# A change to a kernel

A Trainium2 kernel in raw Bass. Each change is traced through the code before it is run; then its result is given, and at the end why.

## The inputs

From the reference program:

~~~python
kernel_name = 'mk_seq_preln_d2_jaxref_r8_522aa0'
~~~

The reference program's inputs, by name, type and shape:

~~~text
L0_attn_encodings: float32 [32, 256, 128]
L0_attn_attn_W: float32 [128, 384]
L0_attn_attn_b: float32 [384]
L0_attn_out_W: float32 [128, 128]
L0_attn_out_b: float32 [128]
L0_ffn_gate: float32 [128, 8]
L0_ffn_W1: float32 [8, 128, 256]
L0_ffn_b1: float32 [8, 256]
L0_ffn_W2: float32 [8, 256, 128]
L0_ffn_b2: float32 [8, 128]
L1_attn_qkv_w: float32 [128, 384]
L1_attn_qkv_b: float32 [384]
L1_attn_out_w: float32 [128, 128]
L1_attn_out_b: float32 [128]
L1_ffn_gate_kernel: float32 [128, 8]
L1_ffn_w0_kernel: float32 [8, 128, 256]
L1_ffn_w1_kernel: float32 [8, 128, 256]
L1_ffn_wo_kernel: float32 [8, 256, 128]
~~~

## The kernel

This version passes the check below. Parts that the changes do not touch are left out, as marked.

~~~python
from contextlib import ExitStack
import concourse.bass as bass
from concourse import mybir
ALU = mybir.AluOpType
ACT = mybir.ActivationFunctionType
AX = mybir.AxisListType
F32 = mybir.dt.float32
F32R = mybir.dt.float32r
BF16 = mybir.dt.bfloat16
U32 = mybir.dt.uint32
I32 = mybir.dt.int32
P = 128
D = 128
SEQ = 256
TILES = SEQ // P
HEADS = 16
HD = D // HEADS
GROUPS = 4
SLOTS = HEADS // GROUPS
EXPERTS = 8
HID = 256
CHUNKS = HID // P
EPS = 1e-5
SCALE = float(HD) ** -0.5
FILL = -10000.0
FLOOR = -FILL / SCALE
NEG = -1e30
RING = 3
VG, VC = 137, 32
VW = GROUPS * VG
ATTN_SLOTS = 12
UNITS = 3 * GROUPS
PICKS = 2
GRANULE = 256
TOKENS = 32 * SEQ
EARLY = 26
GRANULES = 72
GRANULES_A = -((8 * 255 - EARLY * 512) // GRANULE)
GRANULES_B = GRANULES - GRANULES_A
UNROLL = 12
STRIDE = GRANULE + TOKENS
ROW = D + 2
SPILL = EXPERTS * STRIDE
TURN_AT = ({(3, 4): 0, (3, 8): 1, (4, 1): 2, (4, 4): 3, (4, 7): 4, (4, 10): 5, (5, 1): 6, (5, 4): 7, (5, 7): 8, (5, 10): 9,
# ... lines 45 to 47 left out
LAST_STATIC = 17
FILL_AT = 19
STOP = 60
ADD_AT = {69: 0, 70: 1, 72: 2, 74: 3, 75: 4, 76: 5}
EARLY_DONE = (EARLY * 512 + 8 * 255) // GRANULE
RAMP_AT = {(0, 8): 68, (0, 9): 69, (0, 10): 70, (0, 11): 71, (1, 1): 72, (1, 3): 73, (1, 6): 74, (1, 7): 75, (1, 9): 76}
class Batch:
    def __init__(self, least, loop, count, unroll=RING):
        self.exists = least >= 0 and least < count
        self.past = least >= count
        self.least = min(least, count - 1) if loop is None else least
        self.number = self.least if loop is None else loop * unroll + least
        self.ring = self.least % RING
        self.turn = self.least // RING if loop is None else loop * (unroll // RING) + least // RING
        self.pair = self.least % 2
        self.six = self.least % UNROLL
        self.sixth = self.least // UNROLL if loop is None else loop + least // UNROLL
def pipeline(eng, count, deepest, slots, work, also=None, unroll=RING, done=0, static=0, stop=None, until=None, begin=None):
    stop = stop or count
    first = max(deepest, static)
    while (stop - first) % unroll:
        first += 1
    for i in range(done, first):
        for slot in range(slots):
            work(lambda back, i=i: Batch(i - back, None, count, unroll), slot)
            if begin:
                begin(i, slot)
    with eng.Fori(0, (stop - first) // unroll) as loop:
        for u in range(unroll):
            for slot in range(slots):
                work(lambda back, u=u: Batch(first + u - back, loop, count, unroll), slot)
    for i in range(stop, until or count + deepest):
        for slot in range(slots):
            work(lambda back, i=i: Batch(i - back, None, count, unroll), slot)
            if also:
                also(i, slot)
def run(eng, count, blocks, last):
    for layer, (attention, prepare, table, feed_forward) in enumerate(blocks):
        turns = TURN_AT[layer]
        def with_attention(i, slot):
            step = i - count - layer
            if step == 2 and slot >= 9:
                for k in range(3 * (slot - 9), min(3 * (slot - 8), EXPERTS)):
                    prepare(0, k)
            if layer and step == 3 and slot >= 8:
                for k in range(2 * (slot - 8), 2 * (slot - 7)):
                    prepare(1, k)
            table(step, slot)
            if (step, slot) in turns:
                feed_forward(lambda back: Batch(turns[(step, slot)] - back, None, GRANULES, UNROLL), 0)
        def shifted(at, slot):
            attention(at, slot)
        def after_combine(at, slot):
            attention(lambda back: at(back + 1), slot, at(0))
        def with_experts(i, slot):
            if layer and i in ADD_AT:
                last(ADD_AT[i])
        def with_last_experts(i, slot):
            if (i, slot) in RAMP_AT:
                blocks[0][3](lambda back: Batch(RAMP_AT[(i, slot)] - back, None, GRANULES, UNROLL), 0)
        pipeline(eng, count, 8 + layer, ATTN_SLOTS, after_combine if layer else shifted, with_attention, begin=with_last_experts if layer else None)
        pipeline(eng, GRANULES, 8, 1, feed_forward, with_experts, unroll=UNROLL, done=len(turns), static=LAST_STATIC + 1, stop=STOP, until=None if layer else min(RAMP_AT.values()))
    for part in range(len(ADD_AT), count // 4):
        last(part)
def build(nc, w, x_dram, out_dram):
    BATCHES = x_dram.shape[0]
    with ExitStack() as ctx:
        def sb(name, shape, dt=F32):
            return ctx.enter_context(nc.sbuf_tensor(name, shape, dt))
        def sem(name):
            return ctx.enter_context(nc.semaphore(name))
        X = sb("X", [P, BATCHES * TILES, D])
        kz = sb("kz", [P, RING, HEADS, SEQ], F32R)
        q_stack = sb("q_stack", [P, RING, GROUPS, SEQ], F32R)
        halves = sb("halves", [P, RING, 4, SEQ], F32R)
        probs = sb("probs", [P, GROUPS, SLOTS, 3 * P])
        v_pad = sb("v_pad", [P, RING, TILES, VW])
        xn = sb("xn", [P, TILES, D])
# ... lines 126 to 138 left out
        c_fill = sb("c_fill", [P, RING, TILES, HEADS])
        c_u = sb("c_u", [P, RING, TILES * SLOTS, GROUPS, HD + 1])
        o_rows = sb("o_rows", [P, 2, SEQ])
        o_sum = sb("o_sum", [P, TILES * SLOTS, GROUPS, HD + 1])
        o_rden = sb("o_rden", [P, TILES * SLOTS * GROUPS])
        o_norm = sb("o_norm", [P, TILES, D])
        o_t = sb("o_t", [P, SEQ])
# ... lines 146 to 191 left out
        q_flat = q_stack[:, :, :, :].rearrange("p a b c -> p (a b c)")
        k_flat = halves[:, :, :, :].rearrange("p a b c -> p (a b c)")
        s_flat = up_part[:, :, :].rearrange("p e h -> p (e h)")
        z_flat = kz[:, :, :, :].rearrange("p a b c -> p (a b c)")
        p_flat = probs[:, :, :, :].rearrange("p a b c -> p (a b c)")
        d_flat = w_down[:, :, :, :].rearrange("p e c d -> p (e c d)")
        b_up_flat = b_up[:, :, :].rearrange("p e c -> p (e c)")
        def region(at, *shape):
            n = 1
            for a in shape:
                n *= a
            names = "abc"[:len(shape)]
            return p_flat[:, at:at + n].rearrange("p (" + " ".join(names) + ") -> p " + " ".join(names), **{k: a for k, a in zip(names, shape)})
# ... lines 205 to 213 left out
        def space(flat, at, *shape):
            n = 1
            for a in shape:
                n *= a
            return flat[:, at:at + n] if len(shape) == 1 else flat[:, at:at + n].rearrange("p (a b) -> p a b", a=shape[0])
        rows_dram = nc.dram_tensor("rows_dram", [SPILL + GRANULE, ROW], F32, kind="Internal").ap()
        back_dram = nc.dram_tensor("back_dram", [PICKS * TOKENS, D], F32, kind="Internal").ap()
        back_view = [back_dram[s * TOKENS:(s + 1) * TOKENS, :].rearrange("(p n) d -> p n d", p=P) for s in range(PICKS)]
        def turned_hi(b):
            return halves[:, RING - 1, b.pair, :]
        def turned_lo(b):
            return halves[:, RING - 1, 2 + b.pair, :]
        def up_flat(k, part):
            return (q_flat[:, SEQ * GROUPS:], s_flat)[part]
        def wide_ups(b, k):
            first, second = BW[b.pair]
            return ps[:, first:second + 1, k * HID:(k + 1) * HID]
        def both_ups(part):
            return z_flat[:, part * 2 * EXPERTS * HID:(part + 1) * 2 * EXPERTS * HID]
        def up_w(layer, k, part, e):
            if layer:
                return both_ups(part)[:, (2 * e + k) * HID:(2 * e + k + 1) * HID]
            return up_flat(k, part)[:, e * HID:(e + 1) * HID]
        def up_raw(k, e):
            return (raw_b if k else raw_up)[:, e, :]
        ps = ctx.enter_context(nc.psum_tensor("ps", [P, 8, 512], F32))
        BS, BT, BO, BA, BR = (0, 1, 6), (2, 3), 4, 5, 7
        BU, BH, BX, BY = ((2, 3), (4, 1)), 0, 6, (1, 7)
        BW, BHS = ((2, 3), (0, 1)), (BH, 4)
        LG, PO = slice(SEQ, SEQ + 16), slice(496, 512)
        names = """ln_mv rstd_ok xn_ok t_ps xt_hi_ok xt_lo_ok qk_ps qk_hi_ok qk_lo_ok
            v_ps v_ok s_ps s_max m_ok mt_ps m_rep st_ps p_exp p_sel pv_ok o_rows_ok ot_ps o_norm_ok
            t2_ps o_t_ok y_ps x_ok u_ps c_ok cu_ok os_ok b_ok st_ok ag_ok nm_ok rd_ok""".split()
        S = {n: sem("a_" + n) for n in names + ["r_ok"]}
        rnames = """shift_ok xn_ok t_ps rt_ok lg_ps lg_ok top_ok pick_ok pick_f_ok hot_ok taken_ok next_ok
            odds_ok sum_ok id_ok g_ok tail_ok pos_ps place_ok row_ok""".split()
        R = {n: sem("r_" + n) for n in rnames}
        fnames = "t_ps xh_ok xl_ok up_ps silu_ok h_ok ht_ps ht_ok y_ps raw_ok y_ok".split()
        F = {n: sem("f_" + n) for n in fnames}
        rows_sent = [sem(f"rows_sent{r}") for r in range(RING)]
        written = [sem(f"written{r}") for r in range(RING)]
        xs_in = [sem(f"xs_in{r}") for r in range(UNROLL)]
        y_in, combined, filled, b_in = sem("y_in"), sem("combined"), sem("filled"), sem("b_in")
        count_ps, table_ok, tab, spare_ok, lanes_ok = sem("count_ps"), sem("table_ok"), sem("tab"), sem("spare_ok"), sem("lanes_ok")
        taken_zero, starts_ok, spare_zero = sem("taken_zero"), sem("starts_ok"), sem("spare_zero")
        last_in = [sem(f"last_in{r}") for r in range(4)]
        last_a, last_ok, y_first = sem("last_a"), sem("last_ok"), sem("y_first")
        stacks_in = [sem(f"stacks_in{r}") for r in range(RING)]
        x_first, x_rest = sem("x_first"), sem("x_rest")
        w_attn = [sem("w_attn0"), sem("w_attn1")]
        w_raw_in = [sem("w_raw_in0"), sem("w_raw_in1")]
        w_gate_in, w_ffn_in, w_split = sem("w_gate_in"), sem("w_ffn_in"), sem("w_split")
        up_in, up2_in, up_hi, up_split = sem("up_in"), sem("up2_in"), sem("up_hi"), sem("up_split")
        masks_ok, consts_dve, kz_ok = sem("masks_ok"), sem("consts_dve"), sem("kz_ok")
        kz_zero, causal_ok, no_floor = sem("kz_zero"), sem("causal_ok"), sem("no_floor")
        b_v_wide, b_v_ps, b_out_ok = sem("b_v_wide"), sem("b_v_ps"), sem("b_out_ok")
        dve_chain, pool_chain = sem("dve_chain"), sem("pool_chain")
        pool_passed, dve_passed, sp_passed = sem("pool_passed"), sem("dve_passed"), sem("sp_passed")
        stored = sem("stored")
        block = ctx.enter_context(nc.Block())
        def after(eng, s, b, per, count, base):
            if b.exists:
                eng.wait_ge(s, b.number * per + (base * per + count))
            elif b.past:
                eng.wait_ge(s, b.number * per + (base * per + per))
        STACK_DMAS = 3 * SLOTS + 3
        def stacks_done(eng, b, layer):
            if b.exists:
                eng.wait_ge(stacks_in[b.ring], (b.turn + (layer * TURNS[b.ring] + 1)) * (16 * STACK_DMAS))
        def after_norms(eng, s, first, second, layer):
            done = layer * (BATCHES + LAG) + 1
            if first.exists:
                eng.wait_ge(s, first.number + done)
            elif second.exists:
                eng.wait_ge(s, second.number + LAG + done)
            else:
                eng.wait_ge(s, first.number + done)
        def tiles(b):
            return X[:, bass.ds(b.number * TILES, TILES), :]
        def one_tile(b, t):
            return X[:, b.number * TILES + t, :]
        def v_view(r, kt, n):
            return v_pad[:, r, kt, :].rearrange("p (g x) -> p g x", g=GROUPS)[:, :, 0:SLOTS * VC]\
                .rearrange("p g (c y) -> p g c y", c=SLOTS)[:, :, :, 0:n]
        TURNS = [(BATCHES - r + RING - 1) // RING for r in range(RING)]
        FIRST = 4
        X_PARTS = ((4, 8), (8, 16), (16, 24), (24, BATCHES))
        TAB = (20, 20)
        LAG = 5
        def turns_before(b, layer):
            return b.turn + layer * TURNS[b.ring]
        def xs_turn(b, layer):
            return b.sixth + layer * ((GRANULES - b.six + UNROLL - 1) // UNROLL)
        def granule_turn(b, layer):
            return b.turn + layer * (GRANULES // RING)
        x_view = x_dram.rearrange("b (t p) d -> p (b t) d", p=P)
        out_view = out_dram.rearrange("b (t p) d -> p (b t) d", p=P)
        @block.sync
        def _(sp):
            sp.dma_start(X[:, 0:FIRST * TILES, :], x_view[:, 0:FIRST * TILES, :]).then_inc(x_first, 16)
            for layer in range(2):
                sp.dma_start(w_raw[:, layer, :, :], w["qkv_w"][layer]).then_inc(w_raw_in[layer], 16)
                sp.dma_start(b_qk[:, layer, :], w["qk_b"][layer]).then_inc(w_attn[layer], 16)
                sp.dma_start(b_v[:, layer:layer + 1], w["v_b"][layer]).then_inc(w_attn[layer], 16)
                sp.dma_start(w_out[:, layer, :], w["out_w"][layer]).then_inc(w_attn[layer], 16)
                sp.dma_start(b_out[:, layer, :], w["out_b"][layer].partition_broadcast(P)).then_inc(w_attn[layer], 16)
            for layer in range(2):
                sp.dma_start(gate_raw[:, layer, :], w["gate"][layer]).then_inc(w_gate_in, 16)
            sp.dma_start(b_up[:, :, :], w["b1"]).then_inc(w_gate_in, 16)
            def load_up(dst, up, signal):
                sp.dma_start(dst[:, :, :], up.rearrange("e d h -> d e h")).then_inc(signal, 16)
            def load_down(layer):
                sp.dma_start(w_down[:, :, :, :], w["down"][layer].rearrange("e (c p) d -> p e c d", p=P)).then_inc(w_ffn_in, 16)
            def load_later(step):
                if step < len(X_PARTS):
                    part = slice(X_PARTS[step][0] * TILES, X_PARTS[step][1] * TILES)
                    sp.dma_start(X[:, part, :], x_view[:, part, :]).then_inc(x_rest, 16)
                if step == len(X_PARTS):
                    sp.wait_ge(w_split, 2)
                    load_up(raw_up, w["up"][0][0], up_in)
                    load_down(0)
            def early_rows_written(layer):
                for r in range(RING):
                    sp.wait_ge(written[r], 32 * ((GRANULES // RING) * layer + (EARLY_DONE - r + RING - 1) // RING))
            def sp_queries(b, part):
                sp.dma_start(q_stack[32 * part:32 * part + 32, b.ring, :, :].bitcast(F32), halves[:, b.ring, 2 * (part == 1), :].bitcast(F32))\
                  .then_inc(stacks_in[b.ring], 16)
            for layer in range(2):
                base = layer * BATCHES
                def step(at, slot):
                    b = at(0)
                    if layer and b.exists:
                        if b.least == 0:
                            early_rows_written(0)
                        if b.least == RING:
                            sp.wait_ge(F["raw_ok"], GRANULES)
                            load_up(raw_up, w["up"][1][0], up_in)
                            sp.wait_ge(F["y_ps"], GRANULES)
                            load_down(1)
                            for r in range(RING):
                                sp.wait_ge(written[r], 32 * (GRANULES // RING))
                        after(sp, combined, at(1), 1, 1, 0)
                        sp.sem_inc(sp_passed)
                        if b.least == 0:
                            sp.wait_ge(table_ok, 1)
                        for s in range(PICKS):
                            sp.dma_start(y_back[:, s, :, :], back_view[s][:, bass.ds(b.number * TILES, TILES), :]).then_inc(y_in, 16)
                    b = at(layer)
                    at_ring = at(RING + layer)
                    if b.exists:
                        after(sp, S["qk_hi_ok"], b, 1, 1, base)
                        after(sp, S["st_ps"], at_ring, UNITS, UNITS, base)
                        if layer == 0 and b.least < RING:
                            sp.wait_ge(kz_zero, b.least + 1)
                        if layer and b.least == 1:
                            sp.wait_ge(F["up_ps"], GRANULES)
                        for part in (0, 1, 2):
                            if part == 2:
                                sp_queries(b, 0)
                                sp_queries(b, 2)
                                after(sp, S["qk_lo_ok"], b, 1, 1, base)
                                sp_queries(b, 1)
                            for c in range(SLOTS):
                                row = 32 * part + HD * c
                                dst = kz[row:row + HD, b.ring, :, :].rearrange("p (g c) t -> p g c t", c=SLOTS)[:, :, c, :]
                                sp.dma_start(dst.bitcast(F32), halves[32 * c:32 * c + 32, b.ring, 1 + 2 * (part == 2), :].bitcast(F32))\
                                  .then_inc(stacks_in[b.ring], 16)
                        if layer == 0 and b.least <= len(X_PARTS):
                            load_later(b.least)
                pipeline(sp, BATCHES, 4 + layer, 1, step)
                sp.wait_ge(S["pv_ok"], BATCHES * GROUPS * (layer + 1))
                if layer:
                    sp.dma_start(raw_b, w["up"][1][1].rearrange("e d h -> d e h")).then_inc(up2_in, 16)
                sp.wait_ge(table_ok, 2 * layer + 1)
                for r in range(RING):
                    sp.wait_ge(rows_sent[r], 64 * (TURNS[r] * layer + (EARLY - r + RING - 1) // RING))
                def granule(at, slot):
                    b = at(0)
                    if b.exists:
                        back = at(UNROLL)
                        if layer == 0 and b.least == 4:
                            sp.wait_ge(up_split, EXPERTS)
                            sp.dma_start(b_down, w["b2"].rearrange("e d -> (e d)").partition_broadcast(P)).then_inc(b_in, 16)
                        if b.least == FILL_AT + 4:
                            for r in range(RING):
                                sp.wait_ge(rows_sent[r], 64 * TURNS[r] * (layer + 1))
                            sp.wait_ge(filled, 16 * (1 + EXPERTS * (layer + 1)))
                            sp.wait_ge(table_ok, 2 * layer + 2)
                        if back.exists:
                            sp.wait_ge(written[back.ring], (granule_turn(back, layer) + 1) * 32)
                            sp.sem_inc(sp_passed)
                            after(sp, F["t_ps"], back, 1, 1, layer * GRANULES)
                            sp.sem_inc(sp_passed)
                        base_row = sp.value_load(tables[0:1, 0, bass.ds(b.number, 1)], min_val=0, max_val=SPILL)
                        sp.dma_start(xs[:, b.six, :, :], rows_dram[bass.ds(base_row, GRANULE), :].rearrange("(p t) c -> p t c", t=TILES)).then_inc(xs_in[b.six], 16)
                        if b.least in range(FILL_AT, FILL_AT + 4):
                            if b.least == FILL_AT:
                                sp.wait_ge(spare_ok, layer + 1)
                                if layer == 0:
                                    sp.dma_start(rows_dram[SPILL:SPILL + GRANULE, :].rearrange("(p t) c -> p t c", t=TILES), spare[:, :, :]).then_inc(filled, 16)
                                sp.wait_ge(starts_ok, layer + 1)
                            for k in (2 * (b.least - FILL_AT), 2 * (b.least - FILL_AT) + 1):
                                at_row = sp.value_load(starts[0:1, k:k + 1], min_val=0, max_val=SPILL)
                                sp.dma_start(rows_dram[bass.ds(at_row, GRANULE), :].rearrange("(p t) c -> p t c", t=TILES), spare[:, :, :]).then_inc(filled, 16)
                pipeline(sp, GRANULES, UNROLL, 1, granule, unroll=UNROLL, static=LAST_STATIC + 1)
            def load_results(i):
                for s in range(PICKS):
                    sp.dma_start(back4[i % 4][:, s, :, :], back_view[s][:, i * 4 * TILES:(i + 1) * 4 * TILES, :]).then_inc(last_in[i % 4], 16)
            def store_rows(i):
                sp.wait_ge(last_ok, i + 1)
                sp.dma_start(out_view[:, i * 4 * TILES:(i + 1) * 4 * TILES, :], X[:, i * 4 * TILES:(i + 1) * 4 * TILES, :]).then_inc(stored, 16)
# ... lines 425 to 439 left out
        def _(pool):
            done = [0]
            def link(ins):
                done[0] += 1
                ins.then_inc(pool_chain, 1)
                pool.wait_ge(pool_chain, done[0])
            nc.gpsimd.memset(kz[0:96, 0, :, :].bitcast(F32), 0.0).then_inc(kz_zero, 1)
            nc.gpsimd.memset(minus_half[:, :, :], -0.5)
            link(nc.gpsimd.memset(ident[:, :], 0.0))
# ... lines 449 to 481 left out
            def parts(layer):
                base = layer * BATCHES
                def rstd_of(b, late):
                    after_norms(pool, S["ln_mv"], b, late, layer)
                    nc.gpsimd.tensor_tensor(rstd[:, :, :], var_eps[:, :, :], minus_half[:, :, :], ALU.pow).then_inc(S["r_ok"], 1)
                    if b.exists:
                        after_norms(pool, S["r_ok"], b, late, layer)
                        pool.sem_inc(pool_passed)
                        for t in range(TILES):
                            ins = nc.gpsimd.tensor_scalar(x_shift[:, t:t + 1], mv[:, 0, t, 0:1], -1.0, rstd[:, 0, t:t + 1], ALU.mult, ALU.mult)
                        ins.then_inc(S["rstd_ok"], 1)
                    if late.exists:
                        if not b.exists:
                            after_norms(pool, S["r_ok"], b, late, layer)
                            pool.sem_inc(pool_passed)
                        for t in range(TILES):
                            ins = nc.gpsimd.tensor_scalar(row_shift[:, t:t + 1], mv[:, 1, t, 0:1], -1.0, rstd[:, 1, t:t + 1], ALU.mult, ALU.mult)
                        ins.then_inc(R["shift_ok"], 1)
                def row_ids(b):
                    after(pool, R["xn_ok"], b, 1, 1, base)
                    pool.sem_inc(pool_passed)
                    number = x_row[:, b.ring, :, :, D + 1].bitcast(I32)
                    if b.least == 0:
                        ins = nc.gpsimd.iota(number, pattern=[[TOKENS, PICKS], [1, TILES]], base=0, channel_multiplier=TILES * BATCHES)
                    else:
                        ins = nc.gpsimd.tensor_scalar(number, x_row[:, (b.ring + RING - 1) % RING, :, :, D + 1].bitcast(I32), TILES, None, ALU.add)
                    ins.then_inc(R["id_ok"], 1)
                def send_row(b, k):
                    if k == 0:
                        after(pool, R["row_ok"], b, 1, 1, base)
                        after(pool, R["tail_ok"], b, 1, 1, base)
                        after(pool, R["id_ok"], b, 1, 1, base)
                        pool.sem_inc(pool_passed)
                    s, t = k // TILES, k % TILES
                    nc.gpsimd.indirect_dma_start(out=rows_dram, out_offset=bass.IndirectOffsetOnAxis(ap=row_at[:, b.ring, s, t:t + 1], axis=0),
                                                 in_=x_row[:, b.ring, s, t, :], in_offset=None).then_inc(rows_sent[b.ring], 16)
                def select_unit(b, g, kind):
                    after(pool, S["p_exp"], b, UNITS, 3 * g + kind + 1, base)
                    pool.sem_inc(pool_passed)
                    view = probs[:, g, :, (kind - 1) * SEQ:(kind - 1) * SEQ + P]
                    nc.gpsimd.affine_select(out=view, in_=view, compare_op=ALU.is_ge, fill=0.0, base=0,
                                            pattern=[[0, SLOTS], [1, P]], channel_multiplier=-1).then_inc(S["p_sel"], 1)
                def attention(at, slot, ahead=None):
                    b0, b2, b3, b4, b5, b6, b7 = at(0), at(2), at(3), at(4), at(5), at(6), at(7)
# ... lines 526 to 534 left out
                    if slot == 7 and ahead and ahead.exists:
                        for s in range(PICKS):
                            if s == 0:
                                after(pool, y_in, ahead, 32, 32, 0)
                            else:
                                after(pool, y_first, ahead, 1, 1, 0)
                            pool.sem_inc(pool_passed)
                            nc.gpsimd.tensor_tensor(tiles(ahead), tiles(ahead), y_back[:, s, :, :], ALU.add).then_inc((y_first, combined)[s], 1)
                    if slot == 2 and b4.exists and layer == 0:
                        after(pool, S["rd_ok"], b4, 1, 1, base)
                        nc.gpsimd.tensor_tensor(o_norm[:, :, :].rearrange("p t (h r) -> p (t h) r", r=HD), o_sum[:, :, :, :].rearrange("p a g r -> p (a g) r")[:, :, 0:HD],
                                                o_rden[:, :].unsqueeze(2).broadcast_to([P, TILES * HEADS, HD]), ALU.mult).then_inc(S["o_norm_ok"], 1)
                    if slot == 2 and b0.exists:
                        after(pool, S["xn_ok"], b0, 1, 1, base)
                        if b0.least == 0 and layer == 0:
                            pool.wait_ge(b_out_ok, 2)
                        pool.sem_inc(pool_passed)
                        nc.gpsimd.tensor_tensor(tiles(b0), tiles(b0), b_out[:, layer, :].unsqueeze(1).broadcast_to([P, TILES, D]),
                                                ALU.add).then_inc(S["b_ok"], 1)
                        if layer == 0 and b0.least < RING - 1:
                            nc.gpsimd.memset(kz[0:96, b0.least + 1, :, :].bitcast(F32), 0.0).then_inc(kz_zero, 1)
                def feed_forward(at, slot):
                    b = at(5)
                    if b.exists:
                        after(pool, F["y_ok"], b, 1, 1, layer * GRANULES)
                        pool.sem_inc(pool_passed)
                        for t in range(TILES):
                            nc.gpsimd.indirect_dma_start(out=back_dram, out_offset=bass.IndirectOffsetOnAxis(ap=xs[:, b.six, t, D + 1:D + 2].bitcast(U32), axis=0),
                                                         in_=y_row[:, b.ring, t, :], in_offset=None,
                                                         bounds_check=PICKS * TOKENS - 1, oob_is_err=False).then_inc(written[b.ring], 16)
                def table(step, slot):
                    if step == 6 and slot == 2:
                        pool.wait_ge(rows_sent[RING - 1], 64 * TURNS[RING - 1] * (layer + 1))
                        nc.gpsimd.memset(spare[:, :, :], 0.0).then_inc(spare_zero, 1)
                        pool.wait_ge(spare_zero, layer + 1)
                        nc.gpsimd.memset(spare[:, :, D + 1:D + 2], 1.0).then_inc(spare_ok, 1)
# ... lines 571 to 573 left out
        def _(act):
            act.wait_ge(consts_dve, 1)
            act.wait_ge(masks_ok, 2)
            def key_ones(r):
                nc.scalar.activation(kz[96:P, r, :, :], one_rows[96:P, :].unsqueeze(2).broadcast_to([32, HEADS, SEQ]), ACT.Copy).then_inc(kz_ok, 1)
            key_ones(0)
            def norm_t_hi(b, base):
                after(act, S["t_ps"], b, 1, 1, base)
                nc.scalar.activation(xt_hi[:, b.ring, :], ps[:, BA, 0:SEQ], ACT.Copy).then_inc(S["xt_hi_ok"], 1)
            def parts(layer):
                base = layer * BATCHES
                def attention(at, slot, ahead=None):
                    b0, b1, b2, b3, b4, b5, b6 = (at(i) for i in range(7))
                    b, u = (b2, slot - 9) if slot >= 9 else (b3, slot + 3)
                    if b.exists:
                        g, kind = u // 3, u % 3
                        if layer and b.least == 0 and u == 0:
                            for r in range(RING):
                                act.wait_ge(written[r], 32 * (GRANULES // RING))
                        after(act, S["st_ps"], b, UNITS, u + 1, base)
                        p = at(3) if slot >= 9 else at(4)
                        if kind == 0:
                            after(act, S["pv_ok"], p, GROUPS, g + 1, base)
                        dst = (probs[:, g, 0:2, 0:SEQ], probs[:, g, 2:4, 0:SEQ], probs[:, g, :, SEQ:3 * P])[kind]
                        nc.scalar.activation(dst, ps[:, BT[u % 2], :].rearrange("p (c q) -> p c q", q=SEQ if kind < 2 else P), ACT.Exp, scale=SCALE)\
                          .then_inc(S["p_exp"], 1)
                    if slot == 1 and b0.exists:
                        after(act, S["rstd_ok"], b0, 1, 1, base)
                        after(act, S["t_ps"], b1, 1, 1, base)
                        for t in range(TILES):
                            ins = nc.scalar.activation(xn[:, t, :], X[:, b0.number * TILES + t, :], ACT.Identity, bias=x_shift[:, t:t + 1], scale=rstd[:, 0, t:t + 1])
                        ins.then_inc(S["xn_ok"], 1)
                    if slot == 0 and b4.exists:
                        after(act, S["pv_ok"], b4, GROUPS, GROUPS, base)
                        after(act, S["ot_ps"], at(5), 1, 1, base)
                        nc.scalar.activation(o_rows[:, :, :].rearrange("p a t -> p (a t)"), ps[:, BO, :], ACT.Copy)\
                          .then_inc(S["o_rows_ok"], 1)
                    if slot == 1 and b1.exists:
                        after(act, S["v_ps"], b1, 1, 1, base)
                        after(act, S["pv_ok"], b4, GROUPS, GROUPS, base)
                        for t in range(TILES):
                            ins = nc.scalar.activation(v_view(b1.ring, t, HD), ps[:, BA, t * P:(t + 1) * P].rearrange("p (g c r) -> p g c r", g=GROUPS, c=SLOTS), ACT.Copy)
                        ins.then_inc(S["v_ok"], 1)
                    if slot == 5 and b4.exists:
                        after(act, S["t2_ps"], b4, 1, 1, base)
                        nc.scalar.activation(o_t[:, :], ps[:, BR, 0:SEQ], ACT.Copy).then_inc(S["o_t_ok"], 1)
                    if slot == 3 and b0.exists:
                        norm_t_hi(b0, base)
                    if slot == 4 and b5.exists:
                        after(act, R["shift_ok"], b5, 1, 1, base)
                        past = at(5 + RING)
                        if past.exists:
                            act.wait_ge(rows_sent[past.ring], (turns_before(past, layer) + 1) * 64)
                        elif layer and b5.least < RING:
                            act.wait_ge(rows_sent[b5.ring], TURNS[b5.ring] * 64)
                        if layer and b5.least == RING - 1:
                            act.wait_ge(filled, 16 * (1 + EXPERTS))
                        for t in range(TILES):
                            ins = nc.scalar.activation(x_row[:, b5.ring, :, t, 0:D], one_tile(b5, t).unsqueeze(1).broadcast_to([P, PICKS, D]), ACT.Identity, bias=row_shift[:, t:t + 1], scale=rstd[:, 1, t:t + 1])
                        ins.then_inc(R["xn_ok"], 1)
                    if slot == 5 and b0.exists:
                        if b0.least == 0:
                            act.wait_ge(w_attn[layer], 64)
                        after(act, S["qk_ps"], b0, 1, 1, base)
                        stacks_done(act, at(RING), layer)
                        for t in range(2):
                            ins = nc.scalar.activation(halves[:, b0.ring, t, :], ps[:, BA, t * SEQ:(t + 1) * SEQ], ACT.Identity, bias=b_qk[:, layer, t:t + 1])
                        ins.then_inc(S["qk_hi_ok"], 1)
                        if layer == 0 and b0.least < RING - 1:
                            key_ones(b0.least + 1)
                    if slot == 7 and b2.exists:
                        after(act, S["mt_ps"], b2, 1, 1, base)
                        after(act, S["s_ps"], b2, UNITS, UNITS, base)
                        nc.scalar.activation(q_stack[96:P, b2.ring, :, :], ps[96:P, BA, 0:SEQ].unsqueeze(1).broadcast_to([32, GROUPS, SEQ]), ACT.Copy)\
                          .then_inc(S["m_rep"], 1)
                        if layer == 0:
                            after(act, S["cu_ok"], at(2 + RING), 1, 1, base)
                            nc.scalar.activation(c_fill[:, b2.ring, :, :], neg_m[:, b2.ring, :, :, 0], ACT.Exp, bias=fill_bias[:, :], scale=SCALE)\
                              .then_inc(S["c_ok"], 1)
                    if slot == 10 and b5.exists:
                        after(act, R["t_ps"], b5, 1, 1, base)
                        after(act, R["lg_ps"], b6, 1, 1, base)
                        nc.scalar.activation(rt[:, :], ps[:, BR, 0:SEQ], ACT.Copy).then_inc(R["rt_ok"], 1)
                    if slot == 4 and b6.exists:
                        after(act, R["top_ok"], b6, 1, 1, base)
                        after(act, R["tail_ok"], at(7), 1, 1, base)
                        for t in range(TILES):
                            ins = nc.scalar.activation(odds[:, t, 0:1], top[:, t, 0:1], ACT.Exp, scale=-1.0, bias=top[:, t, 1:2])
                        ins.then_inc(R["odds_ok"], 1)
                fbase = layer * GRANULES
                def feed_forward(at, slot):
                    b1, b2, b3, b4, b5 = (at(i) for i in range(1, 6))
                    if b1.exists:
                        after(act, F["t_ps"], b1, 1, 1, fbase)
                        after(act, F["up_ps"], at(3), 1, 1, fbase)
                        if b1.least == 0:
                            act.wait_ge(stacks_in[RING - 1], 16 * STACK_DMAS * TURNS[RING - 1] * (layer + 1))
                        nc.scalar.activation(turned_hi(b1), ps[:, BX, 0:SEQ], ACT.Copy).then_inc(F["xh_ok"], 1)
                    if b5.exists:
                        after(act, *((F["y_ps"] if layer else F["raw_ok"]), b5, 1, 1, 0 if layer == 0 else fbase))
                        past = at(8)
                        if past.exists:
                            act.wait_ge(written[past.ring], (granule_turn(past, layer) + 1) * 32)
                        elif layer and b5.least < RING:
                            act.wait_ge(written[b5.ring], 32 * (GRANULES // RING))
                        for t in range(TILES):
                            ins = nc.scalar.activation(y_row[:, b5.ring, t, :], ps[:, BY[layer], t * D:(t + 1) * D], ACT.Copy, scale=xs[:, b5.six, t, D:D + 1])
                        ins.then_inc(F["y_ok"], 1)
                    if layer and b2.exists:
                        after(act, F["up_ps"], b2, 1, 1, fbase)
# ... lines 684 to 698 left out
                def prepare(k, e):
                    if e == 0 and k == 0:
                        act.wait_ge(S["st_ps"], BATCHES * UNITS * (layer + 1))
                        act.wait_ge(up_in, 16 * (layer + 1))
                    if e == 0 and k == 1:
                        act.wait_ge(up2_in, 16)
                    nc.scalar.activation(up_w(layer, k, 0, e), up_raw(k, e), ACT.Copy).then_inc(up_hi, 1)
# ... lines 706 to 708 left out
        def _(pe):
# ... lines 710 to 714 left out
            def parts(layer):
                base = layer * BATCHES
                def turn_norm(b):
                    after(pe, S["xn_ok"], b, 1, 1, base)
                    if b.least == 0 and layer == 0:
                        pe.wait_ge(masks_ok, 1)
                    for t in range(TILES):
                        ins = nc.tensor.transpose(ps[:, BA, t * P:(t + 1) * P], xn[:, t, :], ident[:, :])
                    ins.then_inc(S["t_ps"], 1)
                def attention(at, slot, ahead=None):
                    b0, b1, b2, b3, b4, b5, b6, b7 = (at(i) for i in range(8))
                    b, u = (b1, slot - 6) if slot >= 6 else (b2, slot + 6)
                    if b.exists:
# ... lines 728 to 733 left out
                        if u >= 3:
                            after(pe, S["s_max"], b, UNITS, u - 2, base)
                        else:
                            after(pe, S["s_max"], at(2), UNITS, UNITS - 2 + u, base)
                        bank = ps[:, BS[u % 3], :]
                        if kind != 1:
                            if u == 0 and b.least == 0 and layer == 0:
                                pe.wait_ge(causal_ok, 1)
                            nc.tensor.matmul(bank.rearrange("p (c k) -> p c k", c=SLOTS), ident_b[:, :], mask_b[:, :].unsqueeze(1).broadcast_to([P, SLOTS, P]),
                                             start=True, stop=False, skip_group_check=True)
                        nc.tensor.matmul(bank, q_stack[0:96, b.ring, g, qt * P:(qt + 1) * P], kz[0:96, b.ring, g * SLOTS:(g + 1) * SLOTS, kt * P:(kt + 1) * P],
                                         start=(kind == 1), stop=True, skip_group_check=True).then_inc(S["s_ps"], 1)
                    if slot == 8 and b2.exists:
# ... lines 747 to 754 left out
                    if b.exists:
# ... lines 756 to 760 left out
                        if u >= 2:
                            after(pe, S["p_exp"], b, UNITS, u - 1, base)
                        else:
                            after(pe, S["p_exp"], at(3), UNITS, UNITS - 1 + u, base)
                        heads, kt = (range(2), range(2, 4), range(4))[kind], kind // 2
                        for j, c in enumerate(heads):
                            n = SEQ - kt * P
                            ins = nc.tensor.matmul(ps[:, BT[u % 2], j * n:(j + 1) * n], kz[:, b.ring, g * SLOTS + c, kt * P:(kt + 1) * P],
                                                   q_stack[:, b.ring, g, kt * P:], start=True, stop=True, skip_group_check=True)
                        ins.then_inc(S["st_ps"], 1)
                    if slot in (2, 5, 8, 11) and b3.exists:
                        g = (slot - 2) // 3
# ... lines 773 to 777 left out
                        for kt in range(TILES):
                            for c in range(SLOTS):
                                lo = g * P + c * VC if g < 3 else 3 * VG + c * VC
                                ins = nc.tensor.matmul(ps[32 * c:32 * c + 32, BO, col + kt * P:col + SEQ], v_pad[:, b3.ring, kt, lo:lo + 32],
# ... lines 782 to 828 left out
                    if slot == 0 and b3.exists and layer == 0:
# ... lines 830 to 835 left out
                        for t, kt, m, first in ((0, 0, 0, True), (0, 1, 1, False), (1, 1, 0, True)):
                            vv = v_view(b3.ring, kt, HD + 1)
                            ins = nc.tensor.matmul(ps[:, BA, t * 144:(t + 1) * 144], later[:, m, :], vv, start=first, stop=(kt == 1), skip_group_check=True)
                        ins.then_inc(S["u_ps"], 1)
# ... lines 840 to 872 left out
                def feed_forward(at, slot):
# ... lines 874 to 876 left out
                    if b2.exists:
                        if b2.least == 0:
                            pe.wait_ge(table_ok, 2 * layer + 1)
                            pe.wait_ge(S["p_exp"], after_all * UNITS)
                            pe.wait_ge(S["o_rows_ok"], after_all)
                            pe.wait_ge(up_split, EXPERTS * (1 + 2 * layer))
# ... lines 883 to 893 left out
                    if b3.exists:
                        after(pe, F["h_ok"], b3, 1, 1, fbase)
                        after(pe, F["ht_ok"], b4, 1, 1, fbase)
                        if b3.least == 0:
                            pe.wait_ge(S["s_max"], after_all * UNITS)
                        for ch in range(CHUNKS):
                            for t in range(TILES):
# ... lines 901 to 915 left out
                    if b0.exists:
                        pe.wait_ge(xs_in[b0.six], (xs_turn(b0, layer) + 1) * 16)
                        if b0.least == 0:
                            pe.wait_ge(S["s_max"], after_all * UNITS)
                        after(pe, F["xl_ok"], b1, 1, 1, fbase)
                        for t in range(TILES):
# ... lines 922 to 926 left out
        def _(dve):
# ... lines 928 to 937 left out
            for r in range(RING):
                for g in range(GROUPS):
                    at = g * VG + HD
                    ins = nc.vector.memset(v_pad[:, r, :, at:at + 3 * VC + 1:VC], 1.0)
            ins.then_inc(consts_dve, 1)
            chain = [1]
            def link(ins):
                chain[0] += 1
                ins.then_inc(dve_chain, 1)
                dve.wait_ge(dve_chain, chain[0])
            def weights(layer):
                dve.wait_ge(w_attn[layer], 64)
                nc.vector.tensor_copy(o_norm[:, layer, :], b_v[:, layer:layer + 1].broadcast_to([P, D])).then_inc(b_v_wide, 1)
                dve.wait_ge(w_raw_in[layer], 16)
                link(nc.vector.tensor_copy(w_hi[:, layer, :, :], w_raw[:, layer, :, :]))
                nc.vector.tensor_tensor(w_lo[:, layer, :, :], w_raw[:, layer, :, :], w_hi[:, layer, :, :].bitcast(F32), ALU.subtract).then_inc(w_split, 1)
            def output_bias():
                dve.wait_ge(b_v_ps, 2)
                for layer in range(2):
                    nc.vector.tensor_tensor(b_out[:, layer, :], b_out[:, layer, :], ps[:, BR, layer * D:(layer + 1) * D], ALU.add).then_inc(b_out_ok, 1)
            def parts(layer):
                base = layer * BATCHES
                def stats_of(b, late):
                    if late.exists:
                        after(dve, S["x_ok"], late, 1, 1, base)
                        dve.sem_inc(dve_passed)
                    if b.exists and layer:
                        after(dve, combined, b, 1, 1, 0)
                        dve.sem_inc(dve_passed)
                    two = [(k, one) for k, one in enumerate((b, late)) if one.exists]
                    for k, one in reversed(two):
# ... lines 969 to 971 left out
                    after_norms(dve, S["st_ok"], b, late, layer)
                    dve.sem_inc(dve_passed)
                    for k, one in two:
                        for t in range(TILES):
# ... lines 976 to 979 left out
                def norm_t_lo(b):
                    after(dve, S["xt_hi_ok"], b, 1, 1, base)
                    nc.vector.tensor_tensor(xt_lo[:, b.ring, :], ps[:, BA, 0:SEQ], xt_hi[:, b.ring, :].bitcast(F32), ALU.subtract).then_inc(S["xt_lo_ok"], 1)
                def choose(b, past):
                    if layer == 0 and b.least == 0:
                        dve.wait_ge(lanes_ok, 3)
                    after(dve, R["lg_ok"], b, 1, 1, base)
                    dve.sem_inc(dve_passed)
                    after(dve, R["odds_ok"], past, 1, 1, base)
                    dve.sem_inc(dve_passed)
                    for t in range(TILES):
                        ins = nc.vector.max(top[:, t, :], lg[:, t, :])
                    ins.then_inc(R["top_ok"], 1)
                    after(dve, R["top_ok"], b, 1, 1, base)
                    dve.sem_inc(dve_passed)
                    for t in range(TILES):
                        ins = nc.vector.max_index(pick[:, t, :], top[:, t, :], lg[:, t, :])
# ... lines 997 to 1008 left out
                def rows_of(b):
                    after(dve, R["pos_ps"], b, 1, 1, base)
                    nc.vector.tensor_tensor(place[:, :, :, :], hot[:, :, :, :], ps[:, BA, PO].rearrange("p (t e) -> p t e", t=TILES).unsqueeze(1).broadcast_to([P, PICKS, TILES, EXPERTS]),
                                            ALU.mult).then_inc(R["place_ok"], 1)
                    after(dve, R["place_ok"], b, 1, 1, base)
                    with nc.allow_low_precision(reason="row numbers under 2 ** 17 are exact"):
                        nc.vector.tensor_reduce(row_at[:, b.ring, :, :], place[:, :, :, :], AX.X, ALU.add).then_inc(R["row_ok"], 1)
                def attention(at, slot, ahead=None):
# ... lines 1017 to 1020 left out
                    def maximum(pieces):
                        if b.exists and not sent[0]:
                            after(dve, S["s_ps"], b, UNITS, u + 1, base)
                            nc.vector.tensor_reduce(neg_max[:, b.ring, (0, 1, 1)[kind], (0, 0, 1)[kind], g * SLOTS:(g + 1) * SLOTS], ps[:, BS[u % 3], :].rearrange("p (c k) -> p c k", c=SLOTS),
                                                    AX.X, ALU.max, negate=True).then_inc(S["s_max"], 1)
                        sent[0] = 1
# ... lines 1027 to 1041 left out
                    if slot == 1 and b3.exists and layer == 0:
                        after(dve, S["u_ps"], b3, 1, 1, base)
                        after(dve, S["c_ok"], b3, 1, 1, base)
                        for t in range(TILES):
                            out = c_u[:, b3.ring, t * SLOTS:(t + 1) * SLOTS, :, :]
                            ins = nc.vector.tensor_tensor(out, ps[:, BA, t * 144:(t + 1) * 144].rearrange("p (g c r) -> p c g r", g=GROUPS, c=SLOTS),
                                                          c_fill[:, b3.ring, t, :].rearrange("p (g c) -> p c g", g=GROUPS).unsqueeze(3).broadcast_to([P, SLOTS, GROUPS, HD + 1]), ALU.mult)
# ... lines 1049 to 1074 left out
                    if slot == 2 and b4.exists:
# ... lines 1076 to 1079 left out
                        if layer == 0:
# ... lines 1081 to 1083 left out
                            after(dve, S["os_ok"], b4, 1, 1, base)
                            nc.vector.reciprocal(rden, o_sum[:, :, :, HD]).then_inc(S["rd_ok"], 1)
                        else:
                            for gg, src in sums:
# ... lines 1088 to 1127 left out
                def prepare(k, e):
                    dve.wait_ge(up_hi, EXPERTS * (layer + k) + e + 1)
                    nc.vector.tensor_tensor(up_w(layer, k, 1, e), up_raw(k, e), up_w(layer, k, 0, e).bitcast(F32), ALU.subtract).then_inc(up_split, 1)
                def table(step, slot):
                    if step == 1 and slot >= 6:
                        table_early(slot - 5)
                    if step == 2 and slot <= 10:
                        for k in range(min(2 * slot, slot + 3), min(2 * slot + 2, slot + 4)):
                            table_early(k + 7)
                    if step == 6:
                        for k in range(min(2 * slot, slot + 8), min(2 * slot + 2, slot + 9)):
                            table_rest(k + 1)
# ... lines 1140 to 1183 left out
                def table_rest(k):
                    V = 2 * EXPERTS
# ... lines 1186 to 1263 left out
            def last(i):
                part = X[:, i * 4 * TILES:(i + 1) * 4 * TILES, :]
                dve.wait_ge(last_in[i % 4], 32 * (i // 4 + 1))
                nc.vector.tensor_tensor(part, part, back4[i % 4][:, 0, :, :], ALU.add).then_inc(last_a, 1)
                dve.wait_ge(last_a, i + 1)
                nc.vector.tensor_tensor(part, part, back4[i % 4][:, 1, :, :], ALU.add).then_inc(last_ok, 1)
            run(dve, BATCHES, [parts(0), parts(1)], last)
def kernel(**inputs):
# ... lines 1272 to 1276 left out
    def dram(name, a):
        a = _np.ascontiguousarray(a)
        arrays[name] = a
        return nc.dram_tensor(name, a.shape, mybir.dt.from_np(a.dtype), kind="ExternalInput").ap()
    i = {k: _np.asarray(v) for k, v in inputs.items()}
    w0, w1 = i["L0_attn_attn_W"], i["L1_attn_qkv_w"]
    b0, b1 = i["L0_attn_attn_b"], i["L1_attn_qkv_b"]
    def columns(a):
        return _np.concatenate([a[:, 0:2].transpose(0, 1, 2, 4, 3).reshape(len(a), 2, D), a[:, 2:3].transpose(0, 1, 3, 2, 4).reshape(len(a), 1, D)], 1)
# ... lines 1286 to 1300 left out
    out = nc.dram_tensor("out", x.shape, F32, kind="ExternalOutput").ap()
# ... lines 1302 to 1305 left out
~~~

## The check

Each version is built for the chip and then run in the instruction-level simulator with its race detector on. The run must end, and the outputs must be finite and agree with the reference within bounds. A version can fail by a data race, a semaphore race, a deadlock, NaN or inf, wrong values, a read of memory that it has not written, or a refusal by the build. The simulator fills memory that was never written with NaN and refuses most reads of bytes that still belong to an earlier tile.

## Change 1, to the kernel above

~~~diff
--- before.py
+++ after.py
@@ -268,7 +268,7 @@
         kz_zero, causal_ok, no_floor = sem("kz_zero"), sem("causal_ok"), sem("no_floor")
         b_v_wide, b_v_ps, b_out_ok = sem("b_v_wide"), sem("b_v_ps"), sem("b_out_ok")
         dve_chain, pool_chain = sem("dve_chain"), sem("pool_chain")
-        pool_passed, dve_passed, sp_passed = sem("pool_passed"), sem("dve_passed"), sem("sp_passed")
+        pool_passed, dve_passed, sp_passed, act_passed = sem("pool_passed"), sem("dve_passed"), sem("sp_passed"), sem("act_passed")
         stored = sem("stored")
         block = ctx.enter_context(nc.Block())
         def after(eng, s, b, per, count, base):
@@ -288,6 +288,10 @@
                 eng.wait_ge(s, second.number + LAG + done)
             else:
                 eng.wait_ge(s, first.number + done)
+        def send_keys(eng, b, part, c):
+            row = 32 * part + HD * c
+            dst = kz[row:row + HD, b.ring, :, :].rearrange("p (g c) t -> p g c t", c=SLOTS)[:, :, c, :]
+            eng.dma_start(dst.bitcast(F32), halves[32 * c:32 * c + 32, b.ring, 1 + 2 * (part == 2), :].bitcast(F32)).then_inc(stacks_in[b.ring], 16)
         def tiles(b):
             return X[:, bass.ds(b.number * TILES, TILES), :]
         def one_tile(b, t):
@@ -373,11 +377,9 @@
                                 sp_queries(b, 2)
                                 after(sp, S["qk_lo_ok"], b, 1, 1, base)
                                 sp_queries(b, 1)
-                            for c in range(SLOTS):
-                                row = 32 * part + HD * c
-                                dst = kz[row:row + HD, b.ring, :, :].rearrange("p (g c) t -> p g c t", c=SLOTS)[:, :, c, :]
-                                sp.dma_start(dst.bitcast(F32), halves[32 * c:32 * c + 32, b.ring, 1 + 2 * (part == 2), :].bitcast(F32))\
-                                  .then_inc(stacks_in[b.ring], 16)
+                            if part == 2:
+                                for c in range(SLOTS):
+                                    send_keys(sp, b, part, c)
                         if layer == 0 and b.least <= len(X_PARTS):
                             load_later(b.least)
                 pipeline(sp, BATCHES, 4 + layer, 1, step)
@@ -641,6 +643,15 @@
                         ins.then_inc(S["qk_hi_ok"], 1)
                         if layer == 0 and b0.least < RING - 1:
                             key_ones(b0.least + 1)
+                    if slot == 9 and b0.exists:
+                        after(act, S["qk_hi_ok"], b0, 1, 1, base)
+                        after(act, S["st_ps"], at(RING), UNITS, UNITS, base)
+                        act.sem_inc(act_passed)
+                        if layer == 0 and b0.least < RING:
+                            act.wait_ge(kz_zero, b0.least + 1)
+                        for part in range(2):
+                            for c in range(SLOTS):
+                                send_keys(act, b0, part, c)
                     if slot == 7 and b2.exists:
                         after(act, S["mt_ps"], b2, 1, 1, base)
                         after(act, S["s_ps"], b2, UNITS, UNITS, base)
~~~

### Trace

1. The diff, hunk by hunk.
 - The semaphore line gains `act_passed`, incremented on the scalar queue only.
 - `send_keys(eng, b, part, c)` is a new helper. It copies `halves[32c:32c+32, ring, 1 or 3]` to 8 rows of `kz` and increments `stacks_in[b.ring]` by 16.
 - The SP step keeps the three query copies and the four key copies of part 2. The eight key copies of parts 0 and 1 leave it.
 - The scalar queue gains a block at `slot == 9` for b0. It waits on `qk_hi_ok`, `st_ps` and, early on, `kz_zero`, then issues the eight copies.

2. Is any copy lost, doubled or changed? `STACK_DMAS = 3 * SLOTS + 3` is 15. SP now issues 3 queries plus 4 keys, which is 7, and ACT issues 2 * 4 = 8. The sum is 15, so each turn still adds 240. The rows are 32*part + 8*c: 0..31 for part 0, 32..63 for part 1 and 64..95 for part 2, which are disjoint. The source index `1 + 2 * (part == 2)` is 1 for parts 0 and 1, and 3 for part 2, as in the removed lines.

3. Operands: a plain SBUF to SBUF copy without a cast (both sides bitcast to F32) is legal on ACT. The Trainium skill, on DMA, has the ACT queue issue hardware-generated copies like SP. `send_keys` sits in `build` before any block uses it, and `kz`, `halves` and `stacks_in` exist there. `act_passed` is a fresh name among the `sem(...)` names printed. No tile is added.

4. Source data. Parts 0 and 1 read `halves[..., 1, :]`, written by ACT at slot 5 with `ins.then_inc(S["qk_hi_ok"], 1)` on the second activation. Being on the same queue would not be enough for a DMA to see that write. The new `after(act, S["qk_hi_ok"], b0, 1, 1, base)` waits for completion: value 1 for batch 0, 11 for batch 10, 32 for batch 31; in layer 1, 33 to 64. Part 2 needs index 3, and SP still waits on `qk_lo_ok` before `send_keys(sp, b, part, c)`.

5. Can the next use of `halves` overwrite a source still being read? ACT at slot 5 does `stacks_done(act, at(RING), layer)`. Batch 3 therefore waits for 240 on ring 0, which includes ACT's own eight copies of batch 0. Those were issued three steps earlier on the same queue and need nothing later from it, so this does not block itself.

6. Destination reuse inside a layer. PE reads `kz[:, b.ring, ...]` in the score matmuls and again in the transposed ones that signal `st_ps`. The block waits `after(act, S["st_ps"], at(RING), UNITS, UNITS, base)`: batch 3 waits for 12, batch 31 for 29*12 = 348. PE issues scores for a batch ahead of its transposed scores, and the skill page on TensorE has matmuls complete in program order. Both readers are finished.

7. Does the `st_ps` wait stall ACT in a cycle? Exponentials use b3 with u = slot + 3 on slots 0..8 and b2 with u = slot - 9 on slots 9..11. At slot 8 ACT has already waited for unit 12 of b3. The new wait names the same count on b3, since RING is 3, so it passes at once. PE starts scores of b0 only when it has become b1, at slot 6 of the next step. The copies at slot 9 of this step precede that need.

8. First trips and the zero fill. Pool zeroes ring 0 at the start (`kz_zero` 1), ring 1 at slot 2 of batch 0 and ring 2 at slot 2 of batch 1. ACT waits for `b0.least + 1`: 1, 2, 3. The fill for batch 1 hangs on `xn_ok` of batch 0 and `b_out_ok`, neither of which needs ACT's slot 9. SP keeps its own `kz_zero` wait for part 2. `key_ones` writes partitions 96..127, disjoint from 0..95. The fills are steps ahead, so ACT is not circularly held.

9. Moved reads lose SP's waits. The one that did not move is `if layer and b.least == 1: sp.wait_ge(F["up_ps"], GRANULES)`. What did it protect? Layer 0's up weights lie in `q_flat[:, SEQ * GROUPS:]`, rings 1 and 2 of `q_stack`, and in `s_flat`. SP still writes the queries and still waits. `kz` holds up weights through `both_ups` only for layer 1. Could an unseen overlay on `z_flat` matter? In layer 1 `after_combine` shifts by one, so b0 = 1 falls at i = 2. By then ACT has run every `RAMP_AT` entry up to (1, 9): 76, whose b5 is granule 71 and waits for `raw_ok` 72. The ordering on ACT is at least as strong as the dropped one. For batch 0 SP had no such wait directly before the copies either; `qk_hi_ok` was what it had.

10. SP also ran `early_rows_written` and `combined` waits ahead of its copies in layer 1. Those serve the `y_back` loads and `rows_dram`. ACT's batch 0 copies reach back through `qk_hi_ok`, `qk_ps`, `xn_ok` and the `combined` wait in `stats_of`. Nothing in `kz` hangs on SP's own position.

11. Layer turnover for rings 0..2 in layer 1: `at(RING)` does not exist and gives no wait. Is the last layer 0 read of `kz` over? `prepare` on ACT waits `S["st_ps"], BATCHES * UNITS * (layer + 1)`, 384, long before. In layer 1, `prepare` writes `z_flat` after `st_ps` 768. PE could only reach that count with complete key stacks, so no ACT copy is still landing.

12. Semaphore question: two queues now increment `stacks_in[r]`. The skill's DMA page warns that two DMAs in flight on one semaphore make partial values meaningless. All printed waits are for whole turns of 240. Can turn n+1 start before turn n is full? Within a layer, ACT's copies and `qk_hi_ok` both follow ACT's `stacks_done` for turn n, and SP's copies follow `qk_hi_ok`. No mixing results. PE's wait for turn n precedes its `st_ps`, which both issuers await. A DVE waiter for `halves` lo is left out; SP's query copies already went out on `qk_hi_ok` before `qk_lo_ok`, so its exposure is unchanged.

13. The FFN reuse of `halves[:, RING - 1]`: ACT waits `stacks_in[RING - 1]` for 240 * 10 per layer before `turned_hi`. TURNS is 11, 11, 10, and ACT's share is in that count. This closes.

14. Weighing: no certain fault was found. The riskiest access is ACT's copy into `kz` rings 1 and 2 at the start of layer 1 without SP's `up_ps` wait. It is closed by `up_flat` placing the layer 0 weights in `q_flat`, and by ACT's own `raw_ok` waits. The residue is the left-out lines of PE and DVE. The forecast is that the version passes.

Verdict before the run: it passes the check (chance of passing: 88 in 100).

### Result

The version passed the check. It also gave the right result on a Trainium2 chip.

## Why change 1 passed

A near version deadlocked:

~~~text
DeadlockException: Deadlock detected!
simulate(): machine quiescent with 45 timeline(s) still parked — deadlock:
  core 0 I-101: parked on SemWait { wait: SyncWait { sync_type: semaphore, id: 116, ant_name: Some("a_st_ps"), wait_mode: sem_ge_imm, wait_value: Some(12), wait_reg: None }, receive_overhead_ns: 0 }
  core 0 I-20400: parked on SemWait { wait: SyncWait { sync_type: semaphore, id: 111, ant_name: Some("a_s_ps"), wait_mode: sem_ge_imm, wait_value: Some(28), wait_reg: None }, receive_overhead_ns: 7 }
[cut]
~~~

From that version to this one:

~~~diff
--- before.py
+++ after.py
@@ -642,4 +642,7 @@
                             ins = nc.scalar.activation(halves[:, b0.ring, t, :], ps[:, BA, t * SEQ:(t + 1) * SEQ], ACT.Identity, bias=b_qk[:, layer, t:t + 1])
                         ins.then_inc(S["qk_hi_ok"], 1)
+                        if layer == 0 and b0.least < RING - 1:
+                            key_ones(b0.least + 1)
+                    if slot == 9 and b0.exists:
                         after(act, S["qk_hi_ok"], b0, 1, 1, base)
                         after(act, S["st_ps"], at(RING), UNITS, UNITS, base)
@@ -650,6 +653,4 @@
                             for c in range(SLOTS):
                                 send_keys(act, b0, part, c)
-                        if layer == 0 and b0.least < RING - 1:
-                            key_ones(b0.least + 1)
                     if slot == 7 and b2.exists:
                         after(act, S["mt_ps"], b2, 1, 1, base)
~~~

ACT now waits for an earlier batch's transposed scores while it must itself keep feeding PE with exponentials. The place decides it: `if slot == 9 and b0.exists:`. For batch 3 the block waits for `st_ps` 12, all units of batch 0. From u = 2 on, PE issues unit u only after `after(pe, S["p_exp"], b, UNITS, u - 1, base)`, so the twelfth unit (u = 11) needs `p_exp` 10.

In the near version the block stood in slot 5. ACT had then issued batch 0's u = 0 to 2 (slots 9 to 11 of the step before) and u = 3 to 8 (slots 0 to 5), nine exponentials. The tenth is in slot 6, behind the wait. PE waits for ACT and ACT for PE. The message's `a_st_ps` wait for 12 fits; SP has the same wait, so which of them I-101 is stays unnamed. The wait for `a_s_ps` 28 = 2 * 12 + 4 is batch 2's fourth score unit, likely DVE behind the stalled PE.

In slot 9 all twelve exponentials of batch 0 are issued, and slot 8 already waited for `st_ps` 12. The rule comes from the code; the message confirms the stall.

The trace in hindsight. The forecast was right. Step 7 decided it: ACT's slot 8 exponential already waits for the same count 12, so the new wait in slot 9 adds no block. The recount agrees, as do 15 copies and 240 per turn, 348 for batch 31, `raw_ok` 72 and 11, 11, 10 turns. No step that the forecast rests on is false. Step 10 has one slip: it says that the waits serve `rows_dram`, but `early_rows_written` waits on `written`, which counts the stores into `back_dram`, the source of the `y_back` loads. Step 14 ranked the layer 1 `kz` copies as riskiest, while the near run shows that the slot of the `st_ps` wait was the fragile place. Steps 10 and 12 lean on PE's left-out waits for the stacks and ahead of `qk_ps`; step 9's overlays, step 11's layer turnover and step 12's shared increments had no run against them, and the passing check and the correct chip result support them.

To carry over. When DMA issue moves to an engine that also produces for the awaited engine, count at the exact slot how many of its own increments the awaited value needs, and check that all are issued before the new wait.
